# A change to a kernel

A Trainium2 kernel in Tile for eight cores. Each change is traced through the code before it is run; then its result is given, and at the end why.

## The inputs

From the reference program:

~~~python
kernel_name = 'mk_adj_resnorm_d1_adj_r2_5f6a17'
_drawn_inputs = setup_float32
def setup_float32(seed: int=0):
    np.random.seed(seed)
    _w = jnp.asarray
    def _rec_inputs():
        import jax
        import jax.numpy as jnp
        _gk = jax.random.key(0)
        x = -9.806e-05 + 1 * jax.random.normal(jax.random.fold_in(_gk, 1), (2048, 128), jnp.float32)
        _a = jax.random.bernoulli(jax.random.fold_in(_gk, 2), 0.00195312, (2048, 2048))
        _a = jnp.logical_or(_a, jnp.swapaxes(_a, -1, -2))
        _a = jnp.logical_or(_a, jnp.eye(2048, dtype=bool))
        _af = _a.astype(jnp.float32)
        _af = _af * jax.random.uniform(jax.random.fold_in(_gk, 3), (2048, 2048), jnp.float32, 0.05, 1)
        adj = _af
        return (x, adj)
    x, adj = _rec_inputs()
    def _L0_gnn_setup():
        import jax, jax.numpy as jnp
        import numpy as np
        N_NODE = 2048
        N_FEA_IN = 128
        N_FEA_OUT = 128
        key = jax.random.key(0)
        k_x, k_a, k_w, k_att = jax.random.split(key, 4)
        stdv_w = 1.0 / np.sqrt(N_FEA_OUT)
        stdv_a = 1.0 / np.sqrt(2 * N_FEA_OUT)
        X = jax.random.normal(k_x, (N_NODE, N_FEA_IN), dtype=jnp.float32)
        A = jax.random.uniform(k_a, (N_NODE, N_NODE), dtype=jnp.float32)
        W = jax.random.uniform(k_w, (N_FEA_IN, N_FEA_OUT), minval=-stdv_w, maxval=stdv_w, dtype=jnp.float32)
        a = jax.random.uniform(k_att, (1, 2 * N_FEA_OUT), minval=-stdv_a, maxval=stdv_a, dtype=jnp.float32)
        return {'X': X, 'A': A, 'W': W, 'a': a}
    _L0_gnn_all = _L0_gnn_setup()
    _L0_gnn_in = {k: v for k, v in _L0_gnn_all.items() if k in ('W', 'a')}
    del _L0_gnn_all
    return {'x': x, 'adj': adj, 'L0_gnn_W': _L0_gnn_in['W'], 'L0_gnn_a': _L0_gnn_in['a']}
def setup_float32(seed=0):
    import zlib
    import numpy as np
    out = dict(_drawn_inputs(seed))
    spreads = {}
    factors = {}
    for name, (base, spread) in spreads.items():
        noise = np.random.default_rng([zlib.crc32(name.encode()), seed]).standard_normal(out[name].shape)
        drawn = base * np.exp(spread * noise) if base else spread * noise
        out[name] = jnp.asarray(drawn.astype(out[name].dtype))
    for name, factor in factors.items():
        out[name] = (out[name] * factor).astype(out[name].dtype)
    return out
def setup_inputs():
    return {k: jnp.asarray(v).astype(jnp.bfloat16) for k, v in setup_float32(0).items()}
~~~

## The kernel

This version passes the check below.

~~~python
from concourse import mybir
from concourse.masks import make_identity
F32 = mybir.dt.float32
BF16 = mybir.dt.bfloat16
ALU = mybir.AluOpType
ACT = mybir.ActivationFunctionType
ENG = mybir.EngineType
N, F, P, C = 2048, 128, 128, 8
FH = F // 2
NT = N // P
R = N // C
GROUP = [list(range(8))]
def input_shard_spec():
    return {"adj": (("core_a", "core_b", "hbm"), None), "x": (("core_a", "core_b", "hbm"), None)}
def kernel(tc, ins, outs):
    nc = tc.nc
    x, adj, w, a = ins["x"], ins["adj"], ins["L0_gnn_W"], ins["L0_gnn_a"]
    out = outs[0]
    with (
        tc.sbuf_pool(name="const", bufs=1) as cp,
        tc.sbuf_pool(name="work", bufs=3) as wp,
        tc.sbuf_pool(name="att", bufs=10) as ap,
        tc.psum_pool(name="pb", bufs=7) as pb,
        tc.psum_pool(name="pT", bufs=1) as pT,
    ):
        nc.scalar.preload_act_table_set("natural_log_exp_and_others")
        ident = cp.tile([P, P], BF16, name="ident")
        make_identity(nc, ident[:])
        ones = cp.tile([P, P], BF16, name="ones")
        nc.gpsimd.memset(ones[:], 1.0)
        tiny = cp.tile([P, 1], F32, name="tiny")
        nc.gpsimd.memset(tiny[:], 6e-20)
        cen = cp.tile([P, F], BF16, name="cen")
        nc.gpsimd.tensor_scalar(cen[:], ident[:], 1.0 / F, None, op0=ALU.subtract)
        warm = cp.tile([P, 512], BF16, name="warm")
        nc.vector.memset(warm[:], 1.0)
        v_own = cp.tile([P, 2, P], BF16, name="v_own")
        f_own = cp.tile([P, 2, 3], F32, name="f_own")
        w_sb = cp.tile([P, F], BF16, name="w_sb")
        a_sb = cp.tile([P, 2 * F], BF16, name="a_sb")
        a_rows = [cp.tile([P, N], BF16, name=f"a_rows{h}") for h in range(2)]
        xo = cp.tile([P, 2, F], BF16, name="xo")
        av = adj[:, :].rearrange("(h p) k -> p h k", h=2)
        nc.sync.dma_start(out=w_sb[:], in_=w[:, :])
        nc.sync.dma_start(out=xo[:], in_=x[:, :].rearrange("(p h) f -> p h f", h=2))
        nc.sync.dma_start(out=a_sb[:], in_=a[0:1, :].broadcast_to([P, 2 * F]))
        for c in range(0, N, 1024):
            nc.sync.dma_start(out=a_rows[0][:, c:c + 1024], in_=av[:, 0, c:c + 1024])
        nc.sync.dma_start(out=a_rows[1][:, 0:768], in_=av[:, 1, 0:768])
        wa = cp.tile([P, 2], BF16, name="wa")
        scr = cp.tile([P, 2, F], BF16, name="scr")
        xoT = cp.tile([P, P, 2], BF16, name="xoT")
        v_all = cp.tile([P, 2 * C, P], BF16, name="v_all")
        f_all = cp.tile([P, C, 6], F32, name="f_all")
        ub = cp.tile([P, 2, P], BF16, name="ub")
        xwo = cp.tile([P, 2, F], BF16, name="xwo")
        xst = cp.tile([P, 2, 6], F32, name="xst")
        xmv = cp.tile([P, 2, 2], F32, name="xmv")
        xw = cp.tile([P, C, 2 * F], BF16, name="xw")
        aT = cp.tile([P, 2, NT, P], BF16, name="aT")
        g = cp.tile([P, NT, N], BF16, name="g")
        gt = [cp.tile([P, NT, P], BF16, name=f"gt{h}") for h in range(2)]
        tall0 = [cp.tile([P, C, FH], BF16, name=f"tall0{c}") for c in range(2)]
        tall1 = [cp.tile([P, C, FH], BF16, name=f"tall1{c}") for c in range(2)]
        every = cp.tile([P, C, 2, F], BF16, name="every")
        def fac(t, c):
            return f_all[:, t % C, 3 * (t // C) + c:3 * (t // C) + c + 1]
        def heat(n, width=512):
            dummy = pb.tile([P, 512], F32, name="bank")
            for _ in range(n):
                nc.tensor.matmul(dummy[:, 0:width], lhsT=warm[:, 0:P], rhs=warm[:, 0:width], start=True, stop=True)
        def wa_half(i):
            sl = slice(F, 2 * F) if i == 0 else slice(0, F)
            nc.vector.scalar_tensor_tensor(
                out=scr[:, i, :], in0=w_sb[:], scalar=1.0, in1=a_sb[:, sl],
                op0=ALU.mult, op1=ALU.mult, accum_out=wa[:, i:i + 1])
        def xT(h, n=1):
            return xoT[:, FH * h:FH * (h + n), :].rearrange("p q c -> p (q c)")
        def a_col(h, t):
            hh, r = divmod(t, C)
            return a_rows[h][:, R * r + P * hh:R * r + P * hh + P]
        def load_aT(h, r0, n, eng):
            tp = pb.tile([P, 2, 2, P], BF16, name="bank")[:, :, 0:n, :]
            for hh in range(2):
                for r in range(n):
                    nc.tensor.transpose(tp[:, hh, r, :], a_col(h, C * hh + r0 + r), ident[:])
            dst = aT[:, h].rearrange("p (hh r) i -> p hh r i", hh=2)[:, :, r0:r0 + n, :]
            nc.vector.tensor_copy(dst, tp) if eng == 0 else nc.scalar.copy(dst, tp)
        def g_part(k, lo, hi, cols=slice(0, P)):
            nc.vector.tensor_scalar(g[:, k, P * lo:P * hi].rearrange("p (t c) -> p t c", c=P)[:, :, cols], v_all[:, lo:hi, cols],
                                    fac(k, 0), fac(k, 1), op0=ALU.mult, op1=ALU.max)
        def att(at, nps, gts, hold=False):
            n, m = at.shape[1], at.shape[2]
            sq = wp.tile([P, 4, P], F32, name="sq")[:, 0:n, 0:m]
            nc.scalar.activation(sq, nps, ACT.Abs)
            nc.scalar.activation(sq, sq, ACT.Ln, bias=tiny[:])
            e = wp.tile([P, 4, P], BF16, name="e")[:, 0:n, 0:m]
            nc.scalar.activation(e, sq, ACT.Exp, scale=-2.0)
            gn = wp.tile([P, 4, P], BF16, name="gn")[:, 0:n, 0:m]
            nc.vector.tensor_tensor(gn, nps, gts, op=ALU.mult)
            def finish():
                nc.vector.tensor_tensor(at, gn, e, op=ALU.mult)
            if hold:
                return finish
            finish()
        def att_tile(n):
            return ap.tile([P, 4, P], BF16, name="at")[:, 0:n, :]
        T = [[None, None], [None, None]]
        def add_T(h, j0, n, at, cs=range(2)):
            for jj in range(n):
                j = j0 + jj
                hh, r = divmod(j, C)
                for c in cs:
                    nc.tensor.matmul(T[h][c][:], lhsT=at[:, jj, :], rhs=xw[:, r, hh * F + c * FH:hh * F + c * FH + FH], start=(j == 0), stop=(j == NT - 1))
        def num1(j0, n, hold=False):
            at = att_tile(n)
            nps = pb.tile([P, 4, P], F32, name="bank")[:, 0:n, :]
            for jj in range(n):
                j = j0 + jj
                for k in range(NT):
                    nc.tensor.matmul(nps[:, jj, :], lhsT=g[:, k, j * P:(j + 1) * P], rhs=aT[:, 1, k, :],
                                     start=(k == 0), stop=(k == NT - 1))
            finish = att(at, nps, gt[1][:, j0:j0 + n, :], hold)
            return (at, finish) if hold else at
        with (
            tc.collective(replica_groups=GROUP, shared_outs=[v_all[:], f_all[:], xw[:], tall0[0][:], tall0[1][:], tall1[0][:], tall1[1][:], every[:]], sems=15) as cc,
            tc.manual_schedule(engines={ENG.PE, ENG.Pool}),
        ):
            done, *free = cc.sems
            sems = iter(free)
            sent = []
            def send(*pairs, of="R p f", to="S p R f", sizes=None):
                sem = next(sems)
                inc = sum(cc.remote_dma_broadcast_einops(dst, src, remote_sem=sem, repeat=f"{of} -> {to}", sizes=sizes, local_sem=done) for dst, src in pairs)
                sent.extend(src for _, src in pairs)
                cc.wait_inc(sem, inc, acquire=[dst for dst, _ in pairs])
            with tc.manual_schedule(engines={ENG.DVE, ENG.Activation}):
                heat(4)
                for h in range(2):
                    tp = pb.tile([P, P], BF16, name="bank")
                    nc.tensor.transpose(tp[:], xo[:, h, :], ident[:])
                    nc.scalar.copy(xoT[:, :, h], tp[:])
                wa_half(1)
                wa_half(0)
                heat(1)
                v_ps = [pb.tile([P, P], F32, name="bank") for _ in range(2)]
                s_ps = pb.tile([P, 2, 2], F32, name="bank")
                for h in range(2):
                    nc.tensor.matmul(v_ps[h][:], lhsT=wa[:, 1:2].broadcast_to([P, P]), rhs=xT(h), start=True, stop=True)
                for h in range(2):
                    nc.tensor.matmul(s_ps[:, h, :], lhsT=xT(h), rhs=wa[:], start=True, stop=True)
                nc.scalar.activation(v_own[:, 0, :], v_ps[0][:], ACT.Exp, scale=0.99)
                for c, by in [(0, 1.0), (1, 0.01)]:
                    nc.scalar.activation(f_own[:, 0, c:c + 1], s_ps[:, 0, 0:1], ACT.Exp, scale=by)
                nc.scalar.activation(v_own[:, 1, :], v_ps[1][:], ACT.Exp, scale=0.99)
                f_flat = f_own[:].rearrange("p h c -> p (h c)")
                send((v_all[:, 0:C, 0:P // 2], v_own[:, 0, 0:P // 2]))
                send((f_all[:, :, 0:2], f_flat[:, 0:2]))
                send((v_all[:, 0:C, P // 2:P], v_own[:, 0, P // 2:P]))
                send((v_all[:, C:2 * C, :], v_own[:, 1, :]))
                for h, c, by in [(0, 2, 0.99), (1, 0, 1.0), (1, 1, 0.01), (1, 2, 0.99)]:
                    nc.scalar.activation(f_own[:, h, c:c + 1], s_ps[:, h, c // 2:c // 2 + 1], ACT.Exp, scale=by)
                send((f_all[:, :, 2:6], f_flat[:, 2:6]))
                for sl in (slice(768, 1280), slice(1280, 2048)):
                    nc.scalar.dma_start(out=a_rows[1][:, sl], in_=av[:, 1, sl])
                u_ps = pb.tile([P, 2, P], F32, name="bank")
                nc.tensor.matmul(u_ps[:].rearrange("p h f -> p (h f)"), lhsT=wa[:, 0:1].broadcast_to([P, P]), rhs=xT(0, 2), start=True, stop=True)
                nc.scalar.activation(ub[:], u_ps[:], ACT.Exp, scale=0.99)
                load_aT(0, 0, 2, 0)
                load_aT(0, 2, 2, 1)
                xw_ps = pT.tile([P, 2, F], F32, name="T")
                for h in range(2):
                    nc.tensor.matmul(xw_ps[:, h, :], lhsT=xT(h), rhs=w_sb[:], start=True, stop=True)
                load_aT(0, 4, 2, 1)
                load_aT(0, 6, 2, 1)
                load_aT(1, 0, 2, 1)
                load_aT(1, 2, 1, 1)
                for half in (slice(0, P // 2), slice(P // 2, P)):
                    g_part(0, 0, C, half)
                g_part(1, 0, C)
                for k in range(2):
                    g_part(k, C, 2 * C)
                for lo in (0, C):
                    g_part(2, lo, lo + C)
            for h in range(2):
                for j in range(NT):
                    nc.gpsimd.tensor_scalar(gt[h][:, j, :], ub[:, h, :], fac(j, 2), 1.0, op0=ALU.mult, op1=ALU.max)
            with tc.manual_schedule(engines={ENG.DVE}):
                nps0 = [pb.tile([P, 4, P], F32, name="bank") for _ in range(4)]
                def num0(k, js):
                    for j in js:
                        nc.tensor.matmul(nps0[j // 4][:, j % 4, :], lhsT=g[:, k, j * P:(j + 1) * P], rhs=aT[:, 0, k, :],
                                         start=(k == 0 and j % 4 == 0), stop=(k == NT - 1), skip_group_check=True)
                for lo in (0, C):
                    for k in range(2):
                        num0(k, range(lo, lo + C))
                for k in range(2, NT):
                    if k > 2:
                        g_part(k, 0, NT)
                    if k in (7, 9):
                        h = k // 8
                        nc.vector.bn_stats(xst[:, h, :], xw_ps[:, h, :])
                        nc.vector.bn_aggr(xmv[:, h, :], xst[:, h, :])
                        nc.vector.tensor_scalar(xwo[:, h, :], xw_ps[:, h, :], xmv[:, h, 0:1], None, op0=ALU.subtract)
                    if k == 9:
                        send((xw[:], xwo[:].rearrange("p h f -> p (h f)")))
                    for r0, n in {3: [(3, 2)], 4: [(5, 2)], 5: [(7, 1)]}.get(k, []):
                        load_aT(1, r0, n, 1)
                    num0(k, range(NT))
            def add_H(m, h, c, rs=range(C)):
                for r in rs:
                    nc.tensor.matmul(H[m][:, c * FH:c * FH + FH], lhsT=aT[:, m, C * h + r, :], rhs=(tall0, tall1)[h][c][:, r, :],
                                     start=False, stop=(h != c and r == C - 1), skip_group_check=True)
            T[0][0] = pT.tile([P, 2, F], F32, name="T")[:, 0, 0:FH]
            a0 = [att_tile(4) for _ in range(4)]
            for q in range(4):
                att(a0[q], nps0[q][:], gt[0][:, 4 * q:4 * q + 4, :])
            b0 = num1(0, 4)
            b1 = num1(4, 4)
            b2 = num1(8, 4)
            b3 = num1(12, 2)
            b4 = num1(14, 1)
            with tc.manual_schedule(engines={ENG.Activation}):
                b5, finish = num1(15, 1, hold=True)
                def move_T(h, c, dst):
                    tm = cp.tile([P, FH], BF16, name=f"tm{h}{c}")
                    nc.vector.tensor_scalar(tm[:], T[h][c][:], f_own[:, h, 1:2], None, op0=ALU.mult)
                    send((dst[:], tm[:]))
                nc.scalar.preload_act_table_set("abs_reciprocal_sqrt_and_small")
                for q in range(4):
                    add_T(0, 4 * q, 4, a0[q], cs=[0])
                move_T(0, 0, tall0[0])
                T[1] = [pb.tile([P, FH], F32, name="bank") for _ in range(2)]
                for j0, n, at in [(0, 4, b0), (4, 4, b1), (8, 4, b2), (12, 2, b3), (14, 1, b4)]:
                    add_T(1, j0, n, at)
                H = [pb.tile([P, F + 1], F32, name="bank") for _ in range(2)]
                for m in range(2):
                    nc.vector.memset(H[m][:, F:F + 1], (F * 1e-5) ** 0.5)
                finish()
                def add_x(m):
                    nc.tensor.matmul(H[m][:, 0:F], lhsT=xT(m), rhs=cen[:], start=True, stop=False, skip_group_check=True)
                add_x(0)
                for c in range(2):
                    add_T(1, 15, 1, b5, cs=[c])
                for c in range(2):
                    move_T(1, c, tall1[c])
                T[0][1] = pb.tile([P, FH], F32, name="bank")
                for q in range(4):
                    add_T(0, 4 * q, 4, a0[q], cs=[1])
                move_T(0, 1, tall0[1])
                add_x(1)
                for m in range(2):
                    add_H(m, 0, 0)
                heat(1, 512)
                add_H(0, 1, 0)
                add_H(1, 1, 0, range(3))
                add_H(0, 1, 1)
                add_H(1, 1, 0, range(3, 6))
                add_H(0, 0, 1)
                add_H(1, 1, 0, range(6, C))
                add_H(1, 1, 1)
                add_H(1, 0, 1)
                ss = cp.tile([P, 2], F32, name="ss")
                rs = cp.tile([P, 2], F32, name="rs")
                sq = cp.tile([P, 2, F + 1], BF16, name="sq_h")
                ob = [cp.tile([P, F], BF16, name=f"ob{h}") for h in range(2)]
                for h in range(2):
                    nc.scalar.activation(sq[:, h, :], H[h][:], ACT.Square, accum_out=ss[:, h:h + 1])
                    nc.scalar.activation(rs[:, h:h + 1], ss[:, h:h + 1], ACT.Abs_reciprocal_sqrt, scale=1.0 / F)
                    nc.vector.tensor_scalar(ob[h][:], H[h][:, 0:F], rs[:, h:h + 1], None, op0=ALU.mult)
            cuts = [slice(0, 32), slice(32, 72), slice(72, 104), slice(104, P)]
            for pieces in ([(0, 0, 64)], [(0, 64, P), (1, 0, 16)], [(1, 16, 80)], [(1, 80, P)]):
                send(*[(every[FH * h + lo // 2:FH * h + hi // 2], ob[h][lo:hi, :]) for h, lo, hi in pieces], to="S p R c f", of="R (p c) f", sizes={"c": 2})
            cc.wait_inc(done, len(sent) * nc.gpsimd.remote_dma_broadcast_local_sem_inc, acquire_for_writing=sent, block_collective=True)
        for src in (w_sb, a_sb, xo, *a_rows, v_all, f_all, xw, *tall0, *tall1):
            nc.sync.keepalive_nop([nc.sync.lower_ap(src[:])])
        ov = out[:, :].rearrange("(r p h) f -> p r (h f)", p=P, h=2)
        for cut in cuts:
            nc.sync.dma_start(out=ov[cut], in_=every[cut].rearrange("p r h f -> p r (h f)"))
        nc.sync.keepalive_nop([nc.sync.lower_ap(every[:])])
~~~

## The check

Each version is built for the chip and then run in the instruction-level simulator with its race detector on. The run must end, and the outputs must be finite and agree with the reference within bounds. A version can fail by a data race, a semaphore race, a deadlock, NaN or inf, wrong values, a read of memory that it has not written, or a refusal by the build. The simulator fills memory that was never written with NaN and refuses most reads of bytes that still belong to an earlier tile. Tile gives a tile its slot at its first write; tiles of one tag take their slots in the order in which the code first writes them, while other ready work may be reordered; a deadlock over slots is found when the kernel is built.

## Change 1, to the kernel above

~~~diff
--- before.py
+++ after.py
@@ -92,7 +92,10 @@
         def att(at, nps, gts, hold=False):
             n, m = at.shape[1], at.shape[2]
             sq = wp.tile([P, 4, P], F32, name="sq")[:, 0:n, 0:m]
-            nc.scalar.activation(sq, nps, ACT.Abs)
+            if hold:
+                nc.vector.scalar_tensor_tensor(out=sq, in0=nps, scalar=-1.0, in1=nps, op0=ALU.mult, op1=ALU.max)
+            else:
+                nc.scalar.activation(sq, nps, ACT.Abs)
             nc.scalar.activation(sq, sq, ACT.Ln, bias=tiny[:])
             e = wp.tile([P, 4, P], BF16, name="e")[:, 0:n, 0:m]
             nc.scalar.activation(e, sq, ACT.Exp, scale=-2.0)
@@ -239,7 +242,6 @@
                 finish()
                 def add_x(m):
                     nc.tensor.matmul(H[m][:, 0:F], lhsT=xT(m), rhs=cen[:], start=True, stop=False, skip_group_check=True)
-                add_x(0)
                 for c in range(2):
                     add_T(1, 15, 1, b5, cs=[c])
                 for c in range(2):
@@ -248,10 +250,11 @@
                 for q in range(4):
                     add_T(0, 4 * q, 4, a0[q], cs=[1])
                 move_T(0, 1, tall0[1])
-                add_x(1)
+                for m in range(2):
+                    add_x(m)
                 for m in range(2):
                     add_H(m, 0, 0)
-                heat(1, 512)
+                heat(1, 448)
                 add_H(0, 1, 0)
                 add_H(1, 1, 0, range(3))
                 add_H(0, 1, 1)
~~~

### Trace

1. The diff, hunk by hunk.
   - `att`: with `hold` true, the `ACT.Abs` activation becomes a VectorE `scalar_tensor_tensor` writing `sq` (tag "sq", SBUF, F32), with `in0=nps` and `in1=nps` (tag "bank", PSUM).
   - `add_x(0)` leaves its place after `finish()`; it opens bank H[0].
   - `add_x(1)` becomes a loop over both m, after `move_T(0, 1, tall0[1])`.
   - `heat(1, 512)` becomes `heat(1, 448)`.

2. Who takes the new branch? `hold` is true only in `num1(15, 1, hold=True)`. There `n = 1`, so `nps` is `[P, 4, P]` cut to `[P, 1, P]` F32, and `sq` is `[P, 1, P]`. Shapes agree. As algebra, max(-1·x, x) = |x|, so the intent is right.

3. Is `sq` written before Ln reads it? The DVE instruction writes it and `nc.scalar.activation(sq, sq, ACT.Ln, bias=tiny[:])` reads it. Tile tracks this read after write and places the cross-engine wait. The next DVE instruction, `tensor_tensor(gn, nps, gts)`, also reads `nps`, on the same engine. The bank is filled by PE with 16 matmuls (k = 0 to 15), and the first reader waits for them. No ordering fault follows.

4. Are the operands legal? `nps` comes from `pb.tile(..., name="bank")`, and `pb` is a `psum_pool`. Both tensor inputs are therefore in PSUM. The Trainium skill's PSUM page states that a VectorE instruction may take at most one tensor input from PSUM; given two, the chip reads the second as zeros without an error. Neither listed exception (pointer scalars, the `MATCH_VALUE_LOAD` pairs) applies: `in1` is a full stream.

5. Does the kernel elsewhere use two PSUM tensors in one DVE instruction? `gn` takes `nps` and `gts`, the latter an SBUF slice of `gt`. `move_T` takes T with `f_own` in SBUF. `xwo` takes `xw_ps` with `xmv` in SBUF. The last `ob` takes H with `rs` in SBUF. Each has one PSUM input, so the new instruction is the only one of its kind.

6. What would the value be if it were executed as the chip does? `g` is a maximum of products of exponentials, hence positive, and `adj` is nonnegative with a positive diagonal, so `nps` > 0. Then max(-nps, 0) = 0, Ln gives ln(6e-20), and Exp at scale -2 gives 1/3.6e-39, about 2.8e38. `gn` is `nps` times a factor of at least 1. Where it exceeds about 1.2, `at` passes the largest finite value and becomes inf; smaller ones give a huge attention weight. Execution under that rule ends in inf, not in a correct |x|.

7. Does moving `add_x(0)` break H[0]? H[0] is first written by `nc.vector.memset(H[m][:, F:F + 1], ...)`, still before. `add_x` then starts with `start=True`, which clears the bank's bits but no data, so column 128 keeps its seed. The first `add_H(0, 0, 0)` comes after both `add_x` calls, and every `add_H` uses `start=False`. For m = 0 and m = 1 the opener precedes all accumulation.

8. Do bank slots change? First writes run: T[1] pair, H pair by memset, T[0][1], then the heat dummy. `add_x(0)` was not the first write to its tile, so the order stays. T[0][1]'s slot does not depend on `add_x(0)`. No slot cycle opens.

9. `heat(1, 448)` writes `dummy[:, 0:448]` from `warm[:, 0:448]`, both within 512 columns; nobody reads the dummy. Sends, semaphores and their increments are untouched.

10. Weighing: the moved matmuls and the narrower heat close. The two-PSUM-input `scalar_tensor_tensor` breaks a stated operand rule on every schedule. How it shows first depends on the builder, which is not printed: a build that checks operands would refuse it before any run; without such a check, zero reads lead to inf, and a simulator that reads both streams would let it pass. As an operand the hardware rules disallow, with memory spaces known at build time, a refusal is the likeliest first failure.

Verdict before the run: the build refuses it (chance of passing: 23 in 100).

### Result

The version was refused by the build.

~~~text
AssertionError: scalar_tensor_tensor: in0 and in1 cannot both be in PSUM; an instruction reads at most one non-scalar input from PSUM (copy one to SBUF first)
~~~

## Trying a fix

Step 4 found this fault: the message's `in0` and `in1` are both `nps`, a "bank" tile in PSUM. One operand must come from SBUF. The `sq` tile already has the right shape and F32 dtype, so copying `nps` there needs no new tile.

~~~diff
--- before.py
+++ after.py
@@ -94,5 +94,6 @@
             sq = wp.tile([P, 4, P], F32, name="sq")[:, 0:n, 0:m]
             if hold:
-                nc.vector.scalar_tensor_tensor(out=sq, in0=nps, scalar=-1.0, in1=nps, op0=ALU.mult, op1=ALU.max)
+                nc.vector.tensor_copy(sq, nps)
+                nc.vector.scalar_tensor_tensor(out=sq, in0=nps, scalar=-1.0, in1=sq, op0=ALU.mult, op1=ALU.max)
             else:
                 nc.scalar.activation(sq, nps, ACT.Abs)
~~~

The second instruction reads one PSUM stream and one SBUF stream, and still yields max(-x, x) on VectorE. Its output covers `in1` element for element at the same addresses, which a one-pass elementwise instruction allows. Tile orders the copy before it and `Ln` after it. No pool or semaphore count changes. The remaining risk is a fault in the moved `add_x` calls that the refusal hid; both still follow the memsets and precede every `add_H`. Chance of passing: 91 in 100.

The patched version passed the check.

The pass confirms that one PSUM stream beside the SBUF copy in `sq` is accepted, and that the moved `add_x` calls and `heat(1, 448)` pass with it; no run tested those hunks alone, and the patched version was not run on a chip. The patch cures the fault. Its price is a second VectorE instruction. After the copy, `in0` could also read `sq`.

## Why change 1 failed

Outside the `MATCH_VALUE_LOAD` pairs, a VectorE instruction may take at most one non-scalar input from PSUM. The builder enforces this as the instruction is created, and the Trainium skill's PSUM page states the same limit for the engine. Before the change, `nc.scalar.activation(sq, nps, ACT.Abs)` had a single tensor input, and the VectorE line `tensor_tensor(gn, nps, gts)` pairs PSUM with an SBUF slice of `gt`.

On a chip. The build refuses this version, so no program exists and nothing reaches a chip.

On a chip. The build refuses this version, so no program exists and nothing reaches a chip.

The trace in hindsight. Step 4 decided it, by following both inputs to `pb` and ruling out the exceptions. Step 5, which cleared the other VectorE lines, also holds.

The result settles the doubt in step 10, where the builder's behaviour was a guess: it does check this operand rule. The patched version agrees with steps 7 to 9, since it keeps the moved `add_x` calls and `heat(1, 448)` and passes the check.

To carry over. When a change adds or edits a VectorE instruction with two tensor inputs, for instance by moving an operation from ScalarE, trace each tensor input to its pool: outside the `MATCH_VALUE_LOAD` pairs, two non-scalar inputs in PSUM are refused, even when both are the same tile.
